# A change to a kernel

A Trainium2 kernel in raw Bass. Each change is traced through the code before it is run; then its result is given, and at the end why.

## The inputs

From the reference program:

~~~python
kernel_name = 'mk_flamingo_gated_d2_seqx_r8_3856e9'
~~~

The reference program's inputs, by name, type and shape:

~~~text
x: float32 [4, 256, 256]
ctx_512: float32 [4, 256, 64]
mask_SxS2_bk1: bool [256, 256]
mask_BxS2_bf0: bool [4, 256]
g_xattn: float32 [2]
g_ffn: float32 [2]
L0_xattn_Wq: float32 [64, 64]
L0_xattn_bq: float32 [64]
L0_xattn_Wk: float32 [64, 64]
L0_xattn_bk: float32 [64]
L0_ffn_router_w: float32 [8, 256]
L0_ffn_shared_gate: float32 [176, 256]
L0_ffn_shared_up: float32 [176, 256]
L0_ffn_shared_down: float32 [256, 176]
L0_ffn_w_gate: float32 [8, 176, 256]
L0_ffn_w_up: float32 [8, 176, 256]
L0_ffn_w_down: float32 [8, 256, 176]
L1_xattn_Wq: float32 [2048, 256]
L1_xattn_w_kc_q: float32 [16, 128, 192]
L1_xattn_w_kc_kv: float32 [16, 128, 64]
L1_xattn_W_qr: float32 [16, 192, 64]
L1_xattn_W_kr: float32 [16, 64, 64]
L1_xattn_Wo: float32 [256, 2048]
L1_ffn_Wr: float32 [256, 8]
L1_ffn_Wg: float32 [8, 256, 256]
L1_ffn_Wu: float32 [8, 256, 256]
L1_ffn_Wd: float32 [8, 256, 256]
~~~

## The kernel

This version passes the check below. Parts that the changes do not touch are left out, as marked.

~~~python
from contextlib import ExitStack
import numpy as np
import concourse.bass as bass
from concourse import mybir
ALU = mybir.AluOpType
ACT = mybir.ActivationFunctionType
F32 = mybir.dt.float32
F32R = mybir.dt.float32r
BF16 = mybir.dt.bfloat16
U8 = mybir.dt.uint8
U32 = mybir.dt.uint32
I32 = mybir.dt.int32
AX = mybir.AxisListType
P = 128
B, S, H = 4, 256, 256
T = S // P
HC = H // P
DC = 64
NE = 8
I0 = 176
J0 = NE * I0 // P
NH = 16
NP = NH // 2
KD, CQ, R = 128, 192, 64
# ... lines 25 to 32 left out
SORTED = NE + MORE
# ... lines 34 to 36 left out
def take(stage, n=1):
    while n != 0:
        if next(stage, "over") == "over":
            assert n is None
            return
        n = n and n - 1
def spread(a, n, b, m):
    for _, s in sorted([((i + 0.5) / n, 0) for i in range(n)] + [((i + 0.5) / m, 1) for i in range(m)]):
        take((a, b)[s])
def run_all(attn0, fold, keys, ffn0, attn1, ffn1_head, weights, plan, tiles):
    scores, fo, f, ks, a = attn0(), fold(), ffn0(0), keys(), None
    take(scores, 2)
    take(f)
    take(scores)
    take(f)
    take(fo)
    take(scores)
# ... lines 54 to 64 stand in the diff
    for b in range(B - 1):
        before, a = a, attn1(b)
        if before:
            take(before)
# ... lines 69 to 89 left out
        spread(a, NP + 1, f, 3)
        spread(a, 12, f, J0 + 1 - 3)
        spread(a, 2, f, NE + 2)
    before, a, heads, w, p, t = a, attn1(B - 1), [ffn1_head(b) for b in range(B)], weights(), plan(), tiles()
# ... lines 94 to 109 left out
    spread(a, 1 + NP + 1, w, 2)
# ... lines 111 to 118 left out
    for _ in range(3):
# ... lines 120 to 141 left out
def flamingo(nc, d, out):
    ctx = ExitStack()
    with ctx:
# ... lines 145 to 148 left out
        ident = sb("ident", [P, P])
# ... lines 150 to 157 left out
        bq0 = sb("bq0", [DC, 1])
        bk0 = sb("bk0", [DC, 1])
        SG = 2 * I0 + NE
        wr1 = sb("wr1", [P, HC, NE])
# ... lines 162 to 169 stand in the diff
        veps = sb("veps", [P, B, T])
        rstd = sb("rstd", [P, B, T])
        f = sb("f", [P, 2, T, H])
        fT = sb("fT", [P, 2, HC, S])
        fTb = sb("fTb", [P, HC, S], BF16)
# ... lines 175 to 180 left out
        at = sb("at", [P, T, 8], U32)
# ... lines 182 to 190 left out
        negm = sb("negm", [P, T, NH])
        negmT = sb("negmT", [NH // 2, S], F32R)
# ... lines 193 to 206 left out
        first = sb("first", [P, 2, NE])
# ... lines 208 to 222 left out
        owner = sb("owner", [1, MORE])
        w_at = sb("w_at", [1, 16], I32)
        fold_space = ExitStack()
        def folding(name, shape):
# ... lines 227 to 239 stand in the diff
        NXIN = 4
        Qm = sb("Qm", [P, 8, S], F32R)
        xin = Qm[:, 0:NXIN].bitcast(F32)
        xT = Qm[:, NXIN:8].rearrange("p (n a) s -> p n a s", n=2)
# ... lines 244 to 246 left out
        ctxn = passing("ctxn", [P, T, NH, DC])
        ctxs = passing("ctxs", [P, 2, NP, S], F32R)
        f2s = passing("f2s", [P, 2, HC * S], F32R)
        Qs = passing("Qs", [P, 2, NP, S], F32R)
        Mq = passing("Mq", [P, 2, HC, NH * DC], F32R)
        w_sgu = passing("w_sgu", [P, HC, SG])
        w_sd = passing("w_sd", [P, 2, H])
        NW, ND = HC * NE * I0, len(PIECES) * H
        late = passing("late", [P, 2 * NW + ND], BF16)
        wg0, wu0 = (late[:, n * NW:(n + 1) * NW].rearrange("p (c n) -> p c n", c=HC) for n in range(2))
# ... lines 257 to 266 left out
        gu_all = passing("gu_all", [P, J0 * 2 * S], BF16)
        gu = gu_all[:, :].rearrange("p (j a s) -> p j a s", j=J0, a=2)
# ... lines 269 to 275 left out
        egh = passing("egh", [P, 2 * J0 * S], BF16)
        egh32 = egh[:, :].bitcast(F32)
        eg, he = (egh[:, n * J0 * S:(n + 1) * J0 * S].rearrange("p (j s) -> p j s", j=J0) for n in range(2))
# ... lines 279 to 282 left out
        f3s = sb("f3s", [P, 2, HC * S], F32R)
# ... lines 284 to 291 left out
        def w1_gu(e, part, c):
            return (NE - 1 - e) * WE + (2 * part + c) * 512
        def w1_d(e, part, i):
            return (NE - 1 - e) * WE + 2048 + (2 * part + i) * H
        def w1_matrix(e, m, part):
            if m == 2:
                return W1[:, w1_d(e, part, 0):w1_d(e, part, 0) + IC * H].rearrange("p (c i) -> p c i", c=IC)
            at = w1_gu(e, part, 0)
            return W1[:, at:at + 1024].rearrange("p (c a i) -> p c a i", c=HC, a=2)[:, :, m]
        bank = [ctx.enter_context(nc.psum_tensor(f"bank{i}", [P, 512], F32)) for i in range(8)]
        def rows(bk):
            return bk[:].rearrange("p (t h) -> p t h", t=T)
# ... lines 304 to 310 stand in the diff
        ld_ga = [sem(f"ld_ga_{n}") for n in range(NGA)]
        ld_qm = [sem(f"ld_qm_{n}") for n in range(2)]
        zeroed = sem("zeroed")
# ... lines 314 to 317 left out
        S_ = {}
        for n in ("neg_half_set mask_f mask_sum var_eps rstd_ready "
                  "rope_step kT_ready k_hi k_split stats_done fx_ready f0_ready f2_ready f3_ready zero_set perm_set qk_sb qk_ready s0_ready "
# ... lines 321 to 327 stand in the diff
            S_[n] = sem(n)
        cnt = {}
        def done(ins, name, k=1):
            cnt[name] = cnt.get(name, 0) + k
            ins.then_inc(S_[name], k)
        def own(eng, name):
            eng.wait_ge(S_[name], cnt[name])
        def loaded(eng, *names):
            for n in names:
                eng.wait_ge(ld[n], n_ld[n])
        block = ctx.enter_context(nc.Block())
        def load(eng, dst, src, name):
            n_ld[name] += 16
            eng.dma_start(dst, src).then_inc(ld[name], 16)
        FILLS0 = J0 + NE
        def wait_fill0(pe, b, i):
            n = b * FILLS0 + i - 2
            if n >= 0:
                pb, k = divmod(n, FILLS0)
                if k < J0:
                    pe.wait_ge(S_["gu_sb"], pb * J0 + k + 1)
                else:
                    pe.wait_ge(S_["de_sb"], pb * NE + k - J0 + 1)
# ... lines 351 to 353 left out
        FILL_Q, FILL_S, FILL_ST, FILLS1 = 1, 5, 5 + NH, 5 + 2 * NH
        def bank1(b, i):
            return bank[5 + (b * FILLS1 + i) % 2]
        def wait_fill1(pe, b, i):
            n = b * FILLS1 + i - 2
            if n >= 0:
                pb, k = divmod(n, FILLS1)
# ... lines 361 to 363 left out
                elif k < FILL_S:
                    n = 4 * pb + k - FILL_Q + 1
                    pe.wait_ge(S_["q_split" if last else "q_full"], 2 * n if last else n)
                elif k < FILL_ST:
                    pe.wait_ge(S_["m_ready"], NH * pb + k - FILL_S + 1)
                else:
                    pe.wait_ge(S_["p_ready"], NH * pb + k - FILL_ST + 1)
# ... lines 371 to 373 left out
        def wait_full(eng, b, i):
            n = SPLITS * b + i - 2
            if n >= 0:
                pb, k = divmod(n, SPLITS)
# ... lines 378 to 384 left out
        def bank_v(b, pr):
            return bank[(7, 4)[pr % 2 if b < B - 1 else 0]]
# ... lines 387 to 393 left out
        def bank_s0(b):
            return bank[(2, 7)[b % 2]]
        def bank_k(n):
# ... lines 397 to 406 stand in the diff
            return bank[i % 2]
        def bank_g(i):
            return bank[2 + i % 2]
# ... lines 410 to 415 left out
        def w1_free(eng, e):
            if e < 5:
                eng.wait_ge(S_["w_used"], 8 * B)
            elif e == 5:
                eng.wait_ge(S_["q_ready"], 4 * B)
            else:
                eng.wait_ge(S_["sT_ready"], NH * B)
# ... lines 423 to 429 left out
        def _(sp):
            load(sp, cxT, d["cxT"], "attn0")
            load(sp, wq0[:], d["wq0T"], "attn0")
            load(sp, wk0[:], d["wk0T"], "attn0")
            load(sp, bq0[:], d["bq0"], "attn0")
            load(sp, bk0[:], d["bk0"], "attn0")
            xv = d["x"].rearrange("b (t p) h -> p b t h", p=P)
            for b in range(B):
                load(sp, x[:, b], xv[:, b], "x")
            load(sp, ident[:], d["ident"], "ident")
            load(sp, ids[:], d["ids"].to_broadcast([P, NE]), "ident")
            load(sp, w_sgu[:, :, 0:I0], d["sgT"].rearrange("(c p) n -> p c n", p=P), "shared")
            load(sp, w_sgu[:, :, I0:2 * I0], d["suT"].rearrange("(c p) n -> p c n", p=P), "shared")
# ... lines 443 to 456 stand in the diff
            load(sp, w_kv[:], d["kkv"], "kkv_wo")
# ... lines 458 to 464 stand in the diff
            load(sp, starts[:], d["starts"], "sort")
            load(sp, first[:], d["first"], "sort")
            sp.wait_ge(S_["zero_set"], 1)
            sp.dma_start(xs.rearrange("(n p) h -> p n h", p=P), zero[:, None, :].to_broadcast([P, SORTED, H])).then_inc(zeroed, 16)
            def load_w1(k):
                e, m = divmod(k, 3)
# ... lines 471 to 474 left out
            def queries_in(b, n):
                sp.wait_ge(S_["q_hi"], 8 * b + 2 * (n + 1))
                if n >= 2:
                    sp.wait_ge(S_["sT_ready"], NH * b + 4 * (n - 1))
                elif b:
                    sp.wait_ge(S_["sT_ready"], NH * b)
                for par in range(2):
                    at = 4 * (n % 2) + 2 * par
                    sp.dma_start(Qm[0:DC, at:at + 2].bitcast(F32),
                                 Qs[DC * par:DC * par + DC, par, 2 * n:2 * n + 2].bitcast(F32)).then_inc(ld_qm[n % 2], 16)
            def maxima_in(b, n):
                sp.wait_ge(S_["mT_sb"], 2 * b + n // 2 + 1)
                at = 4 * (n % 2)
                sp.dma_start(Qm[DC:DC + 1, at:at + 4].bitcast(F32), negmT[at:at + 4, None, :].bitcast(F32)).then_inc(ld_qm[n % 2], 16)
            def load_x(i):
                if i == 0:
                    sp.wait_ge(S_["perm_set"], 2)
                    sp.wait_ge(scattered, 16 * 2 * T * NS)
                    sp.wait_ge(S_["sT_ready"], NH * B)
# ... lines 494 to 544 left out
        def _(pool):
# ... lines 546 to 587 left out
            def gather():
                for par in range(2):
                    pool.wait_ge(y_out[par], 16 * ((SORTED + 1 - par) // 2))
# ... lines 591 to 638 left out
            for n, b in enumerate(LN_ORDER):
# ... lines 640 to 663 left out
                if n == B - 2:
                    pool.wait_ge(S_["s0_masked"], 2 * B)
                    load(pool, wd0, d["wd0T"].rearrange("n p h -> p n h"), "wd0")
            gather()
        @block.scalar
        def _(act):
            def attn0():
                loaded(act, "mask")
                done(act.activation(tgate[:], gates[:], ACT.Tanh), "act_const")
                loaded(act, "ident")
                done(act.activation(ident_b[:], ident[:], ACT.Copy), "act_const")
# ... lines 675 to 682 left out
                done(act.activation(Kl[DC:DC + 1, :], ident[DC:DC + 1, DC:DC + 1].to_broadcast([1, B * S]), ACT.Copy), "act_const")
                yield
            def ffn0(b):
# ... lines 686 to 690 left out
                done(act.activation(flat(fT[:, 0]), bank[0][:], ACT.Copy), "fT0_sb")
# ... lines 692 to 702 left out
                if b >= 1:
                    act.wait_ge(S_["w_used"], 8 * b)
                else:
                    act.wait_ge(S_["mask_sum"], B)
                done(act.activation(hsT[:, 0], bank[0][:, 0:S], ACT.Copy, scale=0.5), "hsT_sb")
                done(act.activation(hsT[0:I0 - P, 1], bank[0][0:I0 - P, S:2 * S], ACT.Copy, scale=0.5), "hsT_sb")
                yield
                if b == 0:
                    act.wait_ge(S_["s0_ready"], B)
                    act.wait_ge(S_["mask_f"], 2)
                    own(act, "act_const")
                if b >= 1:
                    act.wait_ge(S_["he_ready"], J0 * b)
                for j in range(J0):
                    act.wait_ge(S_["gu_ready"], b * J0 + j + 1)
                    done(act.activation(flat(gu[:, j]), bank0(b, j)[:], ACT.Copy), "gu_sb")
# ... lines 719 to 721 left out
                    done(act.activation(eg[:, j], eg[:, j], ACT.Copy, bias=1.0), "eg_ready")
                    yield
                yield
                for n in range(8):
                    m = 8 * b + n
                    act.wait_ge(S_["d_ready"], m + 1)
                    if m >= 2:
                        act.wait_ge(S_["cde_ready"], 2 * (m - 1))
                    done(act.activation(flat(de[:, m % 2]), bank0(b, J0 + n)[:], ACT.Copy), "de_sb")
# ... lines 731 to 734 left out
            def keys():
                yield
                for n in range(2):
                    act.wait_ge(S_["kT_ready"], n + 1)
                    for lo in (0, DC):
# ... lines 740 to 765 stand in the diff
                    done(act.activation(flat(Go[:, 0, 2 * n:2 * n + 2]), bank_go(n)[:], ACT.Copy), "g_hi")
                    yield
            def attn1(b):
                yield
# ... lines 770 to 772 left out
                done(act.activation(f2s[:, 0], bank1(b, 0)[:], ACT.Copy), "f2_hi")
                yield
                def copy_max(g):
# ... lines 776 to 779 left out
                    done(act.activation(negmT[:], bank[7][0:NP, g * S:(g + 1) * S], ACT.Copy), "mT_sb")
                for n in range(4):
                    act.wait_ge(S_["q_ready"], 4 * b + n + 1)
                    if b >= 1 and n == 0:
                        act.wait_ge(S_["sT_ready"], NH * b)
                    for par in range(2):
                        half = slice(DC * par, DC * par + DC)
                        done(act.activation(flat(Qs[half, par, 2 * n:2 * n + 2]), bank1(b, FILL_Q + n)[half, :], ACT.Copy), "q_hi")
                    if b < B - 1:
                        done(act.activation(wait_full(act, b, n), bank1(b, FILL_Q + n)[:], ACT.Copy), "q_full")
                    yield
                for k in range(NP):
                    if k == NP // 2:
                        copy_max(0)
# ... lines 794 to 800 stand in the diff
                        act.wait_ge(S_["sT_ready"], n + 1)
                        if n >= 3:
                            act.wait_ge(S_["pv_ready"], n - 2)
# ... lines 804 to 806 left out
                    if h >= 7 and (h - 7) % 4 == 0:
# ... lines 808 to 811 left out
                        done(act.activation(flat(ctxs[:, 0, 2 * k:2 * k + 2]), bank_c(b)[:], ACT.Copy), "cT_hi")
                        if b < B - 1:
                            done(act.activation(wait_full(act, b, 4 + k), bank_c(b)[:], ACT.Copy), "cT_full")
                    if h < NH + 3:
# ... lines 816 to 818 left out
            def ffn1_head(b):
# ... lines 820 to 823 left out
                else:
                    act.wait_ge(S_["w_used"], 8 * B)
                done(act.activation(flat(fT[:, 0]), bank_head(b)[:], ACT.Copy), "fT3_sb")
                if b == NS:
                    done(act.activation(f3s[:, 0], bank_head(b)[:], ACT.Copy), "f3_hi")
# ... lines 829 to 832 left out
            def weights():
                for e in range(NE):
                    w1_free(act, e)
                    for m in range(3):
                        k = 3 * e + m
                        w1_loaded(act, k)
                        done(act.activation(w1_matrix(e, m, 0), w_in[:, k % NWIN].rearrange("p (c i) -> p c i", c=IC), ACT.Copy), "w1_hi")
# ... lines 840 to 842 left out
            def tiles():
                def lead_x(i):
# ... lines 845 to 847 left out
                    done(act.activation(xT[:, i % 2, 0], bank_x(i)[:, 0:HC * P], ACT.Copy), "xT_hi")
# ... lines 849 to 851 left out
                for s in range(TILES + 3):
# ... lines 853 to 859 left out
                    if 2 <= s < SORTED + 2:
# ... lines 861 to 864 left out
                        done(act.activation(y[:, i % 2], bank_d(i)[:, 0:H], ACT.Copy), "y_sb")
                    if s + 2 < SORTED:
                        lead_x(s + 2)
                    if 1 <= s < TILES + 1:
# ... lines 869 to 872 left out
                        done(act.activation(hTs[:, i % 2, 0], bank_h(i), ACT.Copy), "hT1_hi")
# ... lines 874 to 877 left out
        def _(pe):
# ... lines 879 to 904 left out
            def ffn0(b):
                yield
                pe.wait_ge(S_["f0_ready"], 2 * (b + 1))
                if b == 0:
                    loaded(pe, "ident")
# ... lines 910 to 916 left out
                if b == 0:
                    loaded(pe, "shared")
                else:
                    pe.wait_ge(S_["y_sum"], b)
                    if b >= 2:
                        ctx_left(pe, 4 * (b - 1))
                for t in range(T):
                    for c in range(HC):
# ... lines 925 to 930 left out
                for t in range(T):
                    pe.transpose(bank[0][:, t * P:(t + 1) * P], hs[:, t, 0:P], ident[:])
                for t in range(T):
                    ins = pe.transpose(bank[0][0:I0 - P, S + t * P:S + (t + 1) * P], hs[:, t, P:I0], ident[:])
# ... lines 935 to 937 left out
                loaded(pe, "wg0", "wu0")
                for j in range(J0):
# ... lines 940 to 944 left out
                    for a, w in enumerate((wg0, wu0)):
                        for c in range(HC):
# ... lines 947 to 950 left out
                def weigh(n):
# ... lines 952 to 956 left out
                    pe.wait_ge(S_["cde_ready"], 2 * (m + 1))
                    for a in range(2):
                        ins = pe.matmul(o, ident_b[:], cde[:, m % 2, a], start=False, stop=(q == 3 and a == 1))
                    done(ins, "w_used")
                yield
                loaded(pe, "wd0")
                pe.wait_ge(S_["act_const"], 3)
                pe.wait_ge(S_["hsT_sb"], 2 * (b + 1))
                pe.wait_ge(S_["he_ready"], J0 * (b + 1))
                for n in range(8):
                    t, q = n // 4, n % 4
                    bk = wait_fill0(pe, b, J0 + n)
                    for a in range(2):
                        ps = [(i, j) for i, (e, j, _, _) in enumerate(PIECES) if e == 2 * q + a]
# ... lines 971 to 973 left out
                    done(ins, "d_ready")
# ... lines 975 to 978 left out
                    weigh(n)
                    yield
                yield
# ... lines 982 to 1046 stand in the diff
                        pe.wait_ge(S_["g_lo"], 1)
                    for j in range(2):
                        for par in range(2):
                            h = 2 * (2 * n + j) + par
                            ins = pe.matmul(bank_go(n)[par * DC:(par + 1) * DC, j * H:(j + 1) * H], w_kv[:, h], w_o[:, h],
                                            start=True, stop=True)
                    done(ins, "g_fold")
                    yield
            def output(b, t, pr):
                if (t, pr) == (0, 0):
                    pe.wait_ge(S_["cT_lo"], 4 * (b + 1))
                    pe.wait_ge(S_["ctx_ready"], NP * (b + 1))
                for k, (pc, pg) in enumerate(PARTS):
                    ins = pe.matmul(bank[4][:, t * H:(t + 1) * H], ctxs[:, pc, pr, t * P:(t + 1) * P], Go[:, pg, pr],
                                    start=(pr == 0 and k == 0), stop=(pr == NP - 1 and k == 2))
                if (t, pr) == (T - 1, NP - 1):
                    done(ins, "o_ready")
            def attn1(b):
                kb = slice(b * S, (b + 1) * S)
# ... lines 1066 to 1072 stand in the diff
                pe.wait_ge(S_["f2_lo"], b + 1)
                for n in range(4):
                    bk = wait_fill1(pe, b, FILL_Q + n)
                    for j in range(2):
                        pr = 2 * n + j
                        steps = [(c, pm, pf) for c in range(HC) for pm, pf in PARTS]
                        for k, (c, pm, pf) in enumerate(steps):
                            ins = pe.matmul(bk[:, j * S:(j + 1) * S], Mq[:, pm, c, pr * P:(pr + 1) * P],
# ... lines 1081 to 1083 left out
                def turn_max(g):
                    pe.wait_ge(S_["m_ready"], NH * b + NP * (g + 1))
                    if b and g == 0:
                        pe.wait_ge(S_["ctx_ready"], NP * b)
                    for t in range(T):
                        ins = pe.transpose(bank[7][0:NP, g * S + t * P:g * S + (t + 1) * P], negm[:, t, g * NP:(g + 1) * NP], ident[:])
                    done(ins, "mT_ready")
                for h in range(NH):
                    par, pr = h % 2, h // 2
                    bk = wait_fill1(pe, b, FILL_S + h)
                    pe.wait_ge(S_["q_split"], 8 * b + 2 * (pr // 2 + 1))
                    for t in range(T):
                        ins = pe.matmul(bk[:, t * S:(t + 1) * S], Qs[:, par, pr, t * P:(t + 1) * P], Kh[:, kb],
# ... lines 1097 to 1105 left out
                def scores_T(h):
                    par, pr = h % 2, h // 2
# ... lines 1108 to 1110 left out
                    for t in range(T):
                        o = bk[:, t * S:(t + 1) * S]
                        kt = slice(b * S + t * P, b * S + (t + 1) * P)
                        pe.matmul(o, Kh[:, kt], Qs[:, par, pr], start=True, stop=False)
                        ins = pe.matmul(o, Kl[0:DC + 1, kt], Qm[0:DC + 1, qm_at(h)], start=False, stop=True)
                    done(ins, "sT_ready")
                def values(h):
                    n = NH * b + h
# ... lines 1119 to 1124 left out
                    if h == 2:
                        if b == B - 1:
                            pe.wait_ge(S_["ctx_ready"], m)
                        elif b:
                            pe.wait_ge(S_["x3_ready"], b)
                    for t in range(T):
                        for lt in range(T):
                            at, frm = (h % 2 * T + t) * P, (b * T + lt) * (DC + 1)
                            ins = pe.matmul(bank_v(b, h // 2)[:, at:at + P], pT[:, n % 3, lt, t * P:(t + 1) * P], kv_all[:, frm:frm + P],
                                            start=(lt == 0), stop=(lt == 1))
                    done(ins, "pv_ready")
                def turn_ctx(k):
# ... lines 1137 to 1141 left out
                    elif b == B - 1:
# ... lines 1143 to 1145 left out
                    for j in range(2):
                        for t in range(T):
                            pr = 2 * k + j
# ... lines 1149 to 1208 left out
            def tiles():
                more = []
                def turn_x(i):
# ... lines 1212 to 1214 left out
                    elif i == 1:
                        pe.wait_ge(S_["de_sb"], NE * B)
# ... lines 1217 to 1221 left out
                def read_table():
                    pe.wait_ge(S_["table_ready"], 1)
                    _, vs = nc.values_load_multi_w_load_instructions(
# ... lines 1225 to 1232 left out
                def x_of(i, px, c):
                    if i < SORTED:
                        return xT[:, i % 2, px, c * P:(c + 1) * P]
                    at = c * S + (i - SORTED) % T * P
                    return f3s[:, px, at:at + P]
                def gate_up(i):
# ... lines 1239 to 1243 left out
                    if i == 0:
                        pe.wait_ge(S_["de_sb"], NE * B)
                    elif i == 1:
                        pe.wait_ge(S_["y_sum"], B)
# ... lines 1248 to 1290 left out
        def _(dve):
# ... lines 1292 to 1311 left out
            def attn0():
# ... lines 1313 to 1332 left out
                def add(b):
                    k = b % 2
                    dve.wait_ge(S_["exp0"], 2 * (b + 1))
                    dve.wait_ge(S_["act_const"], 1)
# ... lines 1337 to 1396 left out
            def choose(lgs, b):
# ... lines 1398 to 1409 left out
                done(dve.tensor_copy(at_f[:], at[:, :, 0:2]), "router_step")
# ... lines 1411 to 1423 left out
            def ffn0(b):
                if b:
                    dve.wait_ge(S_["fT0_ready"], b)
                    own(dve, "y_sum")
# ... lines 1428 to 1430 left out
                if b:
                    dve.wait_ge(S_["gu_ready"], J0 * b)
# ... lines 1433 to 1446 left out
                for j in range(J0):
                    dve.wait_ge(S_["eg_ready"], J0 * b + j + 1)
                    with nc.allow_low_precision(reason="the reference rounds each step of this sigmoid to bfloat16"):
                        done(dve.reciprocal(eg[:, j], eg[:, j]), "e1")
                    if b and j == 0:
                        dve.wait_ge(S_["d_ready"], NE * b)
# ... lines 1453 to 1455 left out
                    if j < J0 - 1:
                        yield
                own(dve, "e1")
                weigh_up(J0 - 1)
                yield
                for n in range(8):
# ... lines 1462 to 1464 left out
                    dve.wait_ge(S_["de_sb"], m + 1)
                    if m >= 2:
                        dve.wait_ge(S_["w_used"], m - 1)
                    for a in range(2):
                        done(dve.tensor_scalar(cde[:, m % 2, a], de[:, m % 2, a], comb[:, t, 2 * q + a:2 * q + a + 1], None, ALU.mult),
                             "cde_ready")
                yield
                yield
                dve.wait_ge(S_["w_used"], 8 * (b + 1))
                done(dve.tensor_tensor(f[:, 0], rows(bank[3]), f[:, 0], ALU.add), "y_sum")
                own(dve, "y_sum")
# ... lines 1476 to 1479 left out
            def keys():
                yield
                for n in range(2):
                    dve.wait_ge(S_["k_hi"], 2 * n + 2)
                    done(dve.tensor_tensor(Kl[0:DC, n * 512:(n + 1) * 512], bank_k(n)[0:DC, :],
# ... lines 1485 to 1494 stand in the diff
                    done(dve.tensor_tensor(flat(Go[:, 1, 2 * n:2 * n + 2]), bank_go(n)[:], flat(Go[:, 0, 2 * n:2 * n + 2]).bitcast(F32),
                                           ALU.subtract), "g_lo")
                    yield
# ... lines 1498 to 1502 left out
            def attn1(b):
# ... lines 1504 to 1508 left out
                done(dve.tensor_tensor(f2s[:, 1], bank1(b, 0)[:], f2s[:, 0].bitcast(F32), ALU.subtract), "f2_lo")
                yield
                for n in range(4):
# ... lines 1512 to 1514 left out
                    for par in range(2 if b == B - 1 else 0):
                        hi = slice(DC * par, DC * par + DC)
                        lo = slice(DC * (1 - par), DC * (1 - par) + DC)
                        done(dve.tensor_tensor(flat(Qs[lo, par, 2 * n:2 * n + 2]), pb[hi, :],
                                               flat(Qs[hi, par, 2 * n:2 * n + 2]).bitcast(F32), ALU.subtract), "q_split")
# ... lines 1520 to 1522 left out
                for h in range(NH):
                    dve.wait_ge(S_["s_ready"], NH * b + h + 1)
# ... lines 1525 to 1530 left out
                def split_ctx(k):
# ... lines 1532 to 1534 left out
                    done(dve.tensor_tensor(flat(ctxs[:, 1, 2 * k:2 * k + 2]), bank_c(b)[:],
                                           flat(ctxs[:, 0, 2 * k:2 * k + 2]).bitcast(F32), ALU.subtract), "cT_lo")
                for h in range(NH + 4):
                    if h >= 3 and h % 2 and h <= NH + 1:
                        pr = (h - 3) // 2
                        m = NP * b + pr
                        dve.wait_ge(S_["pv_ready"], 2 * (m + 1))
                        if b and pr == 0:
                            dve.wait_ge(S_["cT_ready"], 4 * b)
                        if b == 0 and pr == 0:
                            dve.wait_ge(S_["g_fold"], 4)
                        o = bank_v(b, pr)[:].rearrange("p (a t c) -> p a t c", a=2, t=T)
                        done(dve.reciprocal(rden[:, m % 2], o[:, :, :, DC]), "pv_step")
                        own(dve, "pv_step")
                        done(dve.tensor_tensor(ctxn[:, :, 2 * pr:2 * pr + 2].rearrange("p t a d -> p a t d"), o[:, :, :, 0:DC],
# ... lines 1550 to 1552 left out
                    if h == NH + 3:
                        split_ctx(3)
                    if h < NH + 3:
# ... lines 1556 to 1559 left out
            def ffn1_head(b):
# ... lines 1561 to 1563 left out
                elif b == NS:
                    own(dve, "y_sum")
                normalise(b, f3_of(b), "f3_ready")
                yield
                if b == NS:
                    dve.wait_ge(S_["f3_hi"], 1)
                    done(dve.tensor_tensor(f3s[:, 1], bank_head(b)[:], f3s[:, 0].bitcast(F32), ALU.subtract), "f3_lo")
# ... lines 1571 to 1617 left out
            def tiles():
# ... lines 1619 to 1623 left out
                def add(n):
                    bt, k = divmod(n, 2)
                    b, t = divmod(bt, T)
# ... lines 1627 to 1630 left out
                def add_dense(n):
                    e, t = divmod(n, T)
# ... lines 1633 to 1643 left out
                for s in range(TILES + 3):
# ... lines 1645 to 1657 left out
                    if 1 <= s < TILES + 1:
# ... lines 1659 to 1662 left out
                        done(dve.tensor_tensor(hTs[:, i % 2, 1], bank_h(i), hTs[:, i % 2, 0].bitcast(F32), ALU.subtract), "hT1_lo")
# ... lines 1664 to 1681 left out
def down_pieces(w_down):
    rows = w_down.transpose(0, 2, 1).reshape(J0, P, H)
    out = np.zeros((len(PIECES), P, H), w_down.dtype)
    for n, (_, j, lo, hi) in enumerate(PIECES):
        out[n, lo:hi] = rows[j, lo:hi]
    return out
def kernel(**inputs):
# ... lines 1689 to 1692 left out
    arrays = {
        "x": i["x"], "ctx_512": i["ctx_512"], "cxT": i["ctx_512"].reshape(B * S, DC).T,
        "mask_s": i["mask_SxS2_bk1"], "mask_k": i["mask_BxS2_bf0"].reshape(1, B * S),
        "g": np.stack([i["g_xattn"], i["g_ffn"]]),
        "wq0T": i["L0_xattn_Wq"].T, "wk0T": i["L0_xattn_Wk"].T,
        "bq0": i["L0_xattn_bq"].reshape(DC, 1), "bk0": i["L0_xattn_bk"].reshape(DC, 1),
        "sgT": i["L0_ffn_shared_gate"].T, "suT": i["L0_ffn_shared_up"].T, "rwT": i["L0_ffn_router_w"].T,
# ... lines 1700 to 1706 stand in the diff
        "kkv": i["L1_xattn_w_kc_kv"].transpose(1, 0, 2), "woT": i["L1_xattn_Wo"].T,
        "L1_ffn_Wr": i["L1_ffn_Wr"], "L1_ffn_Wg": i["L1_ffn_Wg"], "L1_ffn_Wu": i["L1_ffn_Wu"], "L1_ffn_Wd": i["L1_ffn_Wd"],
        "ident": np.eye(P, dtype=np.float32), "ids": np.arange(NE, dtype=np.float32)[None], "cos": cos, "sin": sin,
        "tri": np.broadcast_to(P * np.tril(np.ones((NE, NE), np.float32), -1), (P, NE, NE)),
        "steps": np.broadcast_to(P * np.arange(1, 2 * NS, dtype=np.float32), (P, 2 * NS - 1)),
        "starts": np.broadcast_to(P * np.arange(MORE, dtype=np.float32), (P, MORE)),
        "first": np.broadcast_to(P * np.stack([np.arange(NE, dtype=np.float32), NE - 1 - np.arange(NE, dtype=np.float32)]), (P, 2, NE)),
# ... lines 1714 to 1722 left out
~~~

## The check

Each version is built for the chip and then run in the instruction-level simulator with its race detector on. The run must end, and the outputs must be finite and agree with the reference within bounds. A version can fail by a data race, a semaphore race, a deadlock, NaN or inf, wrong values, a read of memory that it has not written, or a refusal by the build. The simulator fills memory that was never written with NaN and refuses most reads of bytes that still belong to an earlier tile.

## Change 1, to the kernel above

~~~diff
--- before.py
+++ after.py
@@ -54,11 +54,10 @@
     take(f)
     take(scores)
     take(f)
-    take(fo)
+    take(fo, 3)
     take(f)
     take(fo)
-    spread(f, J0 + 1, fo, 6)
-    take(fo, 2)
+    spread(f, J0 + 1, fo, 5)
     take(ks, None)
     spread(f, NE + 2, fo, 4)
     take(fo, None)
@@ -162,8 +161,7 @@
         Go = sb("Go", [P, 2, NP, H], F32R)
         probs = sb("probs", [P, 3 * T * S])
         pT = probs[:, :].rearrange("p (n t s) -> p n t s", n=3, t=T)
-        ea_s = [probs[:, n * 512:(n + 1) * 512] for n in range(2)]
-        eb_s = [probs[:, 1024 + n * H:1024 + (n + 1) * H] for n in range(2)]
+        As = [probs[:, n * 512:(n + 1) * 512] for n in range(2)]
         x = sb("x", [P, B, T, H])
         stats = sb("stats", [P, T, 6])
         mv = sb("mv", [P, B, T, 2])
@@ -227,13 +225,13 @@
             return fold_space.enter_context(nc.sbuf_tensor(name, shape, F32))
         w_q = folding("w_q", [P, NH, H])
         w_o = folding("w_o", [P, NH, H])
-        w_kq = folding("w_kq", [P, NH, CQ])
+        w_kqa = folding("w_kqa", [P, NH, KD])
+        w_kqb = folding("w_kqb", [P, NP, KD])
         w_qra = folding("w_qra", [P, NH, R])
         w_qrb = folding("w_qrb", [P, NP, R])
         w_kr = folding("w_kr", [P, NP, DC])
         w_kv = folding("w_kv", [P, NH, DC])
-        f_s = folding("f_s", [P, 2, H])
-        mt_s = folding("mt_s", [P, 2, H])
+        Bs = [folding(f"Bs{n}", [P, 512]) for n in range(2)]
         fold_space.close()
         NWIN = 4
         w_in = sb("w_in", [P, NWIN, IC * H])
@@ -304,7 +302,7 @@
         def flat(ap):
             return ap.rearrange("p a b -> p (a b)")
         ld = {n: sem("ld_" + n) for n in ("ident", "x", "cx", "attn0", "mask", "shared", "wg0", "wu0", "wd0",
-                                          "qr_kr", "kq_0", "kq_1", "wq_0", "wq_1", "kkv_wo", "ffn1", "sort")}
+                                          "qr", "kr", "kq_0", "kq_1", "wq_0", "wq_1", "kkv_wo", "ffn1", "sort")}
         n_ld = {n: 0 for n in ld}
         ld_w1 = [sem(f"ld_w1_{n}") for n in range(NWIN)]
         ld_xin = [sem(f"ld_xin_{n}") for n in range(NXIN)]
@@ -321,7 +319,7 @@
                   "s0_masked max0 exp0 attn0_step x1_ready x2_ready x3_ready half_set w1_hi w1_lo "
                   "fT0_ready fT2_ready fT3_ready fT0_sb f2_hi f2_lo q_full cT_full fT3_sb fTb_ready su_ready gu_ready gu_sb eg_exp eg_ready e1 he_ready "
                   "router_step router_sb router_exp th_ready hs_ready hsT_ready hsT_sb "
-                  "d_ready de_sb cde_ready w_used y_sum e_fold ea_sb eb_sb f_fold f_sb mt_fold mt_sb m_fold m_hi m_lo g_fold g_hi g_lo act_const "
+                  "d_ready de_sb cde_ready w_used y_sum a_fold a_sb b_fold b_sb m_fold m_hi m_lo g_fold g_hi g_lo act_const "
                   "q_ready q_hi q_split s_ready m_ready mT_ready mT_sb sT_ready p_ready pv_ready ctx_ready pv_step "
                   "cT_ready cT_hi cT_lo o_ready r1_ready chosen_ready rank_ready plan_step slots_ready table_ready wk_ready "
                   "xT_ready xT_hi xT_lo f3_hi f3_lo comb_ready gu1_ready t1_ready v1_ready h1_ready hT1_ready hT1_hi hT1_lo d1_ready y_sb acc_ready sum_ready").split():
@@ -397,10 +395,10 @@
             return bank[4 + n]
         def bank_go(n):
             return bank[(6, 7, 5)[n % 3]]
-        def fold_out():
-            return bank[7][:, 0:H].rearrange("p (c k) -> p c k", c=HC)
-        def m_of(part, pr):
-            return Mq[:, part, :, pr * P:(pr + 1) * P]
+        def bank_m(n):
+            return bank[6 + n % 2]
+        def m_of(part, n):
+            return Mq[:, part, n % 2, n // 2 * 512:(n // 2 + 1) * 512]
         def bank_c(b):
             return bank[0 if b < B - 1 else 4]
         def bank_x(i):
@@ -443,14 +441,14 @@
             load(sp, w_sgu[:, :, 2 * I0:SG], d["rwT"].rearrange("(c p) n -> p c n", p=P), "shared")
             load(sp, w_sd[:, 0, :], d["sdT"][0:P, :], "shared")
             load(sp, w_sd[0:I0 - P, 1, :], d["sdT"][P:I0, :], "shared")
+            load(sp, w_qra[:], d["qra"], "qr")
+            load(sp, w_qrb[:], d["qrb"], "qr")
             for g in range(2):
-                hs8 = slice(8 * g, 8 * g + 8)
-                load(sp, w_kq[:, hs8], d["kq"][:, hs8], f"kq_{g}")
-                load(sp, w_q[:, hs8], d["wq"][:, hs8], f"wq_{g}")
-                if g == 0:
-                    load(sp, w_qra[:], d["qra"], "qr_kr")
-                    load(sp, w_qrb[:], d["qrb"], "qr_kr")
-                    load(sp, w_kr[:], d["kr"], "qr_kr")
+                load(sp, w_kqa[:, 8 * g:8 * g + 8], d["kqa"][:, 8 * g:8 * g + 8], f"kq_{g}")
+                load(sp, w_kqb[:, 4 * g:4 * g + 4], d["kqb"][:, 4 * g:4 * g + 4], f"kq_{g}")
+            load(sp, w_kr[:], d["kr"], "kr")
+            for g in range(2):
+                load(sp, w_q[:, 8 * g:8 * g + 8], d["wq"][:, 8 * g:8 * g + 8], f"wq_{g}")
             load(sp, cx, d["ctx_512"].rearrange("b (t p) c -> p (b t) c", p=P), "cx")
             load(sp, cos, d["cos"].rearrange("(t p) c -> p t c", p=P), "cx")
             load(sp, sin, d["sin"].rearrange("(t p) c -> p t c", p=P), "cx")
@@ -458,7 +456,7 @@
             load(sp, w_o[:], d["woT"].rearrange("(h k) c -> k h c", k=KD), "kkv_wo")
             load(sp, wr1[:], d["L1_ffn_Wr"].rearrange("(c p) e -> p c e", p=P), "ffn1")
             sp.wait_ge(S_["g_fold"], 4)
-            sp.wait_ge(S_["m_fold"], NP)
+            sp.wait_ge(S_["m_fold"], 4)
             load(sp, perm_in[:], d["perm_c"], "sort")
             load(sp, tri[:], d["tri"], "sort")
             load(sp, steps[:], d["steps"], "sort")
@@ -740,26 +738,18 @@
                         done(act.activation(Kh[lo:lo + DC, n * 512:(n + 1) * 512], bank_k(n)[0:DC, :], ACT.Copy), "k_hi")
                     yield
             def fold():
-                for s in range(NP + 3):
-                    if s < NP:
-                        act.wait_ge(S_["e_fold"], s + 1)
-                        if s >= 2:
-                            act.wait_ge(S_["f_fold"], s - 1)
-                        done(act.activation(ea_s[s % 2], bank[4][:], ACT.Copy), "ea_sb")
-                        done(act.activation(eb_s[s % 2], bank[5][:, 0:H], ACT.Copy), "eb_sb")
-                    if s >= 3:
-                        act.wait_ge(S_["m_fold"], s - 2)
-                        done(act.activation(m_of(0, s - 3), fold_out(), ACT.Copy), "m_hi")
-                    if 1 <= s < NP + 1:
-                        act.wait_ge(S_["f_fold"], s)
-                        if s >= 3:
-                            act.wait_ge(S_["mt_fold"], s - 2)
-                        done(act.activation(f_s[:, (s - 1) % 2], bank[6][:, 0:H], ACT.Copy), "f_sb")
-                    if 2 <= s < NP + 2:
-                        act.wait_ge(S_["mt_fold"], s - 1)
-                        if s >= 4:
-                            act.wait_ge(S_["m_fold"], s - 3)
-                        done(act.activation(mt_s[:, (s - 2) % 2], bank[7][:, 0:H], ACT.Copy), "mt_sb")
+                for g in range(2):
+                    yield
+                    act.wait_ge(S_["a_fold"], g + 1)
+                    done(act.activation(As[g], bank[4][:], ACT.Copy), "a_sb")
+                    yield
+                for g in range(2):
+                    act.wait_ge(S_["b_fold"], g + 1)
+                    done(act.activation(Bs[g][:], bank[5][:], ACT.Copy), "b_sb")
+                    yield
+                for n in range(4):
+                    act.wait_ge(S_["m_fold"], n + 1)
+                    done(act.activation(m_of(0, n), bank_m(n)[:], ACT.Copy), "m_hi")
                     yield
                 for n in range(4):
                     act.wait_ge(S_["g_fold"], n + 1)
@@ -794,7 +784,7 @@
                     yield
                 yield
                 if b == 0:
-                    act.wait_ge(S_["f_fold"], NP)
+                    act.wait_ge(S_["b_fold"], 2)
                 for h in range(NH + 4):
                     if h < NH:
                         n = NH * b + h
@@ -982,65 +972,68 @@
             def keys():
                 yield
                 pe.wait_ge(S_["rope_step"], 6)
-                pe.wait_ge(S_["eb_sb"], NP)
+                pe.wait_ge(S_["b_sb"], 2)
                 for n in range(2):
                     for k in range(4):
                         ins = pe.transpose(bank_k(n)[0:DC, k * P:(k + 1) * P], kv[:, 4 * n + k, 0:DC], ident[:])
                     done(ins, "kT_ready")
                     yield
             def fold():
-                def both(first):
-                    return ((first + par, slice(DC * par, DC * par + DC)) for par in range(2))
-                def of_q(p):
-                    if p % 4 == 0:
-                        loaded(pe, f"kq_{p // 4}", f"wq_{p // 4}")
-                    if p:
-                        pe.wait_ge(S_["eb_sb"], p)
-                    for h, half in both(2 * p):
-                        pe.matmul(bank[4][:, (h % 2) * H:(h % 2 + 1) * H], w_kq[:, h, 0:P], w_q[:, h], start=True, stop=True)
-                    for h, half in both(2 * p):
-                        ins = pe.matmul(bank[5][half, 0:H], w_kq[:, h, P:CQ], w_q[:, h], start=True, stop=True)
-                    done(ins, "e_fold")
-                def of_r(p):
-                    if p == 0:
-                        loaded(pe, "qr_kr")
-                    pe.wait_ge(S_["eb_sb"], p + 1)
-                    if p:
-                        pe.wait_ge(S_["f_sb"], p)
-                    for h, half in both(2 * p):
-                        pe.matmul(bank[6][half, 0:H], w_qra[:, h], ea_s[p % 2][:, (h % 2) * H:(h % 2 + 1) * H], start=True, stop=False)
-                        ins = pe.matmul(bank[6][half, 0:H], w_qrb[half, p], eb_s[p % 2][half], start=False, stop=True)
-                    done(ins, "f_fold")
-                def of_d(p):
-                    pe.wait_ge(S_["f_sb"], p + 1)
-                    if p == 0:
+                def half(h):
+                    return slice(DC * (h % 2), DC * (h % 2) + DC)
+                def of_r(q):
+                    g = q // 2
+                    if q == 0:
+                        loaded(pe, "qr")
+                    if q % 2 == 0:
+                        loaded(pe, f"kq_{g}")
+                        if g:
+                            pe.wait_ge(S_["a_sb"], g)
+                    for h in range(4 * q, 4 * q + 4):
+                        o = bank[4][half(h), h // 2 % 4 * KD:(h // 2 % 4 + 1) * KD]
+                        pe.matmul(o, w_qra[:, h], w_kqa[:, h], start=True, stop=False)
+                        ins = pe.matmul(o, w_qrb[half(h), h // 2], w_kqb[half(h), h // 2], start=False, stop=True)
+                    if q % 2:
+                        done(ins, "a_fold")
+                def of_d(g):
+                    if g == 0:
+                        loaded(pe, "kr")
+                    else:
+                        pe.wait_ge(S_["b_sb"], g)
+                    pe.wait_ge(S_["a_sb"], g + 1)
+                    for h in range(8 * g, 8 * g + 8):
+                        ins = pe.matmul(bank[5][:, h % 8 * DC:(h % 8 + 1) * DC], As[g][half(h), h // 2 % 4 * KD:(h // 2 % 4 + 1) * KD],
+                                        w_kr[half(h), h // 2], start=True, stop=True)
+                    done(ins, "b_fold")
+                def of_q(n):
+                    g, c = divmod(n, 2)
+                    if c == 0:
+                        loaded(pe, f"wq_{g}")
+                        pe.wait_ge(S_["b_sb"], g + 1)
+                    if n == 1:
                         pe.wait_ge(S_["s0_masked"], 2 * B - 1)
-                    else:
-                        pe.wait_ge(S_["m_lo"], p)
-                    for h, half in both(2 * p):
-                        ins = pe.matmul(bank[7][half, 0:H], w_kr[half, p], f_s[half, p % 2], start=True, stop=True)
-                    done(ins, "mt_fold")
-                def turn(p):
-                    pe.wait_ge(S_["mt_sb"], p + 1)
-                    for c in range(HC):
-                        ins = pe.transpose(bank[7][:, c * P:(c + 1) * P], mt_s[:, p % 2, c * P:(c + 1) * P], ident[:])
+                    elif n >= 2:
+                        pe.wait_ge(S_["m_lo"], n - 1)
+                    for h in range(8 * g, 8 * g + 8):
+                        at = h % 8 * DC
+                        to = min(at + 2 * DC, 8 * DC)
+                        ins = pe.matmul(bank_m(n)[:, at:to], w_q[:, h, c * P:(c + 1) * P], Bs[g][:, at:to], start=True, stop=True)
                     done(ins, "m_fold")
-                for s in range(NP + 3):
-                    if s < NP:
-                        of_q(s)
-                    if s >= 3:
-                        turn(s - 3)
-                    if 1 <= s < NP + 1:
-                        of_r(s - 1)
-                    if 2 <= s < NP + 2:
-                        of_d(s - 2)
+                for q in range(4):
+                    of_r(q)
+                    yield
+                for g in range(2):
+                    of_d(g)
+                    yield
+                for n in range(4):
+                    of_q(n)
                     yield
                 loaded(pe, "kkv_wo")
                 for n in range(4):
                     if n == 0:
-                        pe.wait_ge(S_["f_sb"], NP)
+                        pe.wait_ge(S_["m_lo"], 3)
                     elif n == 1:
-                        pe.wait_ge(S_["m_lo"], NP)
+                        pe.wait_ge(S_["m_lo"], 4)
                     elif n == 2:
                         pe.wait_ge(S_["k_split"], 2)
                     elif n == 3:
@@ -1066,7 +1059,7 @@
                 yield
                 pe.wait_ge(S_["f2_ready"], 2 * (b + 1))
                 if b == 0:
-                    pe.wait_ge(S_["m_lo"], NP)
+                    pe.wait_ge(S_["m_lo"], 4)
                     pe.wait_ge(S_["g_lo"], 4)
                 transpose_f(wait_fill1(pe, b, 0), f[:, 1], "fT2_ready")
                 yield
@@ -1485,10 +1478,11 @@
                                            Kh[0:DC, n * 512:(n + 1) * 512].bitcast(F32), ALU.subtract), "k_split")
                     yield
             def fold():
-                for s in range(NP + 3):
-                    if s >= 3:
-                        dve.wait_ge(S_["m_hi"], s - 2)
-                        done(dve.tensor_tensor(m_of(1, s - 3), fold_out(), m_of(0, s - 3).bitcast(F32), ALU.subtract), "m_lo")
+                for _ in range(6):
+                    yield
+                for n in range(4):
+                    dve.wait_ge(S_["m_hi"], n + 1)
+                    done(dve.tensor_tensor(m_of(1, n), bank_m(n)[:], m_of(0, n).bitcast(F32), ALU.subtract), "m_lo")
                     yield
                 for n in range(4):
                     dve.wait_ge(S_["g_hi"], n + 1)
@@ -1700,7 +1694,8 @@
         "sdT": i["L0_ffn_shared_down"].T,
         "wg0T": i["L0_ffn_w_gate"].reshape(NE * I0, H).T, "wu0T": i["L0_ffn_w_up"].reshape(NE * I0, H).T,
         "wd0T": down_pieces(i["L0_ffn_w_down"]),
-        "wq": i["L1_xattn_Wq"].reshape(NH, KD, H).transpose(1, 0, 2), "kq": i["L1_xattn_w_kc_q"].transpose(1, 0, 2),
+        "wq": i["L1_xattn_Wq"].reshape(NH, KD, H).transpose(1, 0, 2), "kqa": i["L1_xattn_w_kc_q"][:, :, 0:P].transpose(2, 0, 1),
+        "kqb": i["L1_xattn_w_kc_q"][:, :, P:CQ].reshape(NP, 2, KD, R).transpose(1, 3, 0, 2).reshape(P, NP, KD),
         "qra": i["L1_xattn_W_qr"][:, 0:P].transpose(1, 0, 2),
         "qrb": i["L1_xattn_W_qr"][:, P:CQ].reshape(NP, 2, R, R).transpose(1, 2, 0, 3).reshape(P, NP, R),
         "kr": i["L1_xattn_W_kr"].reshape(NP, 2, DC, R).transpose(1, 3, 0, 2).reshape(P, NP, DC),
~~~

### Trace

1. Hunks in order.
   - `run_all`: `fo` takes change, 15 steps to 14.
   - `As` replaces `ea_s`/`eb_s` in `probs`.
   - Fold space: `w_kqa`, `w_kqb` and `Bs` replace `w_kq`, `f_s` and `mt_s`.
   - `ld`: `qr` and `kr` replace `qr_kr`.
   - Semaphores: `a_fold a_sb b_fold b_sb` replace seven names.
   - `bank_m` is bank 6 or 7, and `m_of` takes four blocks of 512.
   - Loads are reordered; sp's `m_fold` wait drops from NP to 4.
   - ACT, PE and DVE `fold` are rewritten: banks 4 (A), 5 (B), 6/7 (M).
   - ACT `attn1` waits `b_fold`; PE `keys` waits `b_sb`; PE `attn1` waits `m_lo` 4.
   - Host arrays `kqa` and `kqb` replace `kq`.

2. Do the generator steps agree? PE yields 4 (`of_r`) + 2 (`of_d`) + 4 (`of_q`) + 4 (output fold) = 14. ACT yields 2·2 + 2 + 4 + 4 = 14. DVE yields 6 + 4 + 4 = 14. `run_all` takes 1 + 3 + 1 + 5 = 10 before `ks`, then 4, then `take(fo, None)`. All three reach the M phase at step 7.

3. Is there a wait cycle?
   - PE step 3 (`of_r(2)`) waits `a_sb` 1. ACT posts it in its own step 2, in the same `take(fo, 3)`, after `a_fold` 1 from PE step 2.
   - PE step 5 needs `a_sb` 1; step 6 needs `b_sb` 1 and `a_sb` 2. ACT steps 4 and 5 provide them.
   - Step 8 needs `s0_masked` 7. The old code wanted that at its third fold step, so the demand is now later.
   - Step 9 needs `m_lo` 1 and step 10 needs `m_lo` 2, posted by DVE steps 7 and 8.
   
   Every producer precedes its consumer.

4. Is the algebra the same?
   - `kqa` is `[cq, h, kd]` for cq 0..127. `kqb` puts par·64 + r on partitions with `[pair, kd]`.
   - `of_r`: lhsT `w_qra[:, h]` is `[128, 64]` and rhs is `[128, 128]`, giving A_h `[64 r, 128 kd]`. The second matmul adds the last 64 cq rows.
   - `of_d`: A_h is `[64, 128]` as lhsT and `w_kr` is `[64 r, 64 d]`, giving B_h `[128 kd, 64 d]`.
   - `of_q`: `w_q` chunk `[128 kd, 128]` with B_h gives `[128 of H, 64 d]`.
   - For n = 3, g = 1 and c = 1: columns land at `Mq[:, part, 1, 512:1024]`, that is h·64 + d. The old layout pr·128 + par·64 + d is the same index.
   
   The values agree up to rounding.

5. `of_q` writes `at:to`, 128 columns for a 64-column head. For h = 0 the columns are 0:128; for h = 1 they are 64:192, with `start=True`, so the surplus is overwritten. For h = 7 `to` is min(576, 512) = 512. All these matmuls have K = 128, and the Trainium skill's TensorE page says MATMULs complete in program order, so the last writer is right. `Bs[g]` is full before it is read, since `b_sb` g+1 is waited.

6. Accumulation bits in bank 4: head 0 opens and closes on partitions 0-63 before head 1 opens on 64-127. Head 2's `start=True` clears only bits of finished columns. No open group is interrupted.

7. Bank handover against ACT and DVE.
   - Bank 4 for g = 1 waits `a_sb` 1. Bank 5 for g = 1 waits `b_sb` 1. Bank 6 at n = 2 waits `m_lo` 1, which follows `m_hi` 1.
   - Output fold n = 0 takes bank 6 after `m_lo` 3, n = 1 takes bank 7 after `m_lo` 4, n = 2 takes bank 5 after `k_split` 2, and n = 3 returns to bank 6 after `g_lo` 1.
   - Keys take banks 4 and 5 after `b_sb` 2. `of_d(1)` had waited `a_sb` 2, so bank 4 is drained too.
   - Bank 7's first M write waits `s0_masked` 7, the value the old code used. The mask lines are left out.

8. SBUF reuse. `w_kqa` is 8192 bytes and `w_kqb` 4096, equal to the old 12288; `Bs` is 2·2048, equal to `f_s` plus `mt_s`. Later tensors keep their offsets. sp's overwrite waits `m_fold` 4 and `g_fold` 4, after the last reads of `w_q`, `Bs` and `w_o`. `pT` reuses `probs` after `b_fold` 2, the last read of `As`. One wait moves: within `fold`, nothing ahead of `m_hi` 1 waits `s0_masked` 7 any longer. It would matter only if nothing outside `fold` keeps that order and `Mq` shares bytes with an attention-0 buffer, and the lines of `passing` are left out.

9. Loads: `kq_g` collects two DMAs and `loaded` waits the full 32. `qr` also has two. `kr` and `wq_g` are each awaited before first use. Semaphores fall by three names and gain one load, so no limit is approached.

10. Which PE array rows does each new matmul use? In `of_d`, the lhsT is `As[g][half(h), ...]` and the rhs `w_kr[half(h), h // 2]`. Head 0 is K = 64 on rows 0-63; head 1 is K = 64 on rows 64-127. They are therefore different row tiles. The output is `bank[5][:, h % 8 * DC:(h % 8 + 1) * DC]`, all 128 partitions: head 0 writes columns 0:64 of bank 5 and head 1 writes 64:128, in the same four quadrants.

11. Does anything order head 0's write before head 1's? `of_d(0)` waits `kr` and `a_sb` 1 before its loop; `done(ins, "b_fold")` comes only after the eighth matmul. Between the matmuls there is no wait. The Trainium skill's PSUM page warns that two TensorE writes from different row tiles of one tiling mode into one bank × quadrant raise a collision, and that software must synchronise them. Its TensorE page states that matmuls on distinct row groups run concurrently, with starts a few nanoseconds apart. Completion in program order does not keep the writes apart in time.

12. Did the replaced code do this? Old `of_d` wrote `bank[7][half, 0:H]`, so rows 0-63 went to partitions 0-63 and rows 64-127 to 64-127, in different quadrants. Its `of_q` had K = 128 throughout. New `of_r` keeps the diagonal placement: `w_qrb[half(h)]` into `bank[4][half(h)]`. Only `of_d` sends both row halves into all quadrants of one bank, eight heads in alternation, twice. That is an unordered PSUM bank conflict on every schedule.

13. Weighing: the counts, algebra, handovers and space close. The remaining fault is the alternating row tiles in bank 5 inside `of_d`, first met at heads 0 and 1 of g = 0, before anything later could fail. The doubt is whether the detector models row-tile concurrency within TensorE or treats that queue as one ordered stream; in the latter case the version would pass. The forecast is a bank conflict, with substantial weight left for a pass.

Verdict before the run: it fails with a data race (chance of passing: 46 in 100).

### Result

The version failed with a data race.

~~~text
PsumBankConflict: PSUM bank conflict (core 0): PE WRITE(bank5) and the earlier PE WRITE(bank5) both use PSUM bank 5, partitions 0-31, and nothing orders them: the earlier instruction is PE instruction #61 and engine PE is only synchronized with PE instructions through #40. PSUM collision: two Tensor Engine matmuls from different row tiles (stationary operands at SBUF partitions 0 and 64, tiling mode 64x128) write the same PSUM bank quadrant (partitions 0-127 and 0-127) without ordering. The PE array runs different row tiles of one tiling mode concurrently; on trn2 this is NRT error 1004 (PSUM_COLLISION) at 4 or more fp32 columns per matmul and silently wrong sums at 1-2 columns.
Prior Instruction I-1977 :  PE Matmult wait:S[a_sb]>=1 out=[dt.float32@bank5_set:[[512, 128], [1, 64]]] in=[dt.float32@w_kr_set:[[512, 64], [1, 64]], dt.float32@probs_set:[[1536, 64], [1, 128]]] start_tensor_calc=True stop_tensor_calc=True tile_size=(64, 128) tile_position=(0, 0) 
Current Instruction I-1978 :  PE Matmult out=[dt.float32@bank5_set+64:[[512, 128], [1, 64]]] in=[dt.float32@w_kr_set+32768:[[512, 64], [1, 64]], dt.float32@probs_set+98304:[[1536, 64], [1, 128]]] start_tensor_calc=True stop_tensor_calc=True tile_size=(64, 128) tile_position=(64, 0) 
~~~

## Trying a fix

Steps 10 to 12 found this fault. I-1977 and I-1978 are heads 0 and 1 of `of_d(0)`, row tiles (0, 0) and (64, 0), both on bank 5. The repair must put a completion wait between the even and the odd heads of each group.

~~~diff
--- before.py
+++ after.py
@@ -745,5 +745,5 @@
                     yield
                 for g in range(2):
-                    act.wait_ge(S_["b_fold"], g + 1)
+                    act.wait_ge(S_["b_fold"], 2 * (g + 1))
                     done(act.activation(Bs[g][:], bank[5][:], ACT.Copy), "b_sb")
                     yield
@@ -785,5 +785,5 @@
                 yield
                 if b == 0:
-                    act.wait_ge(S_["b_fold"], 2)
+                    act.wait_ge(S_["b_fold"], 4)
                 for h in range(NH + 4):
                     if h < NH:
@@ -1002,8 +1002,11 @@
                         pe.wait_ge(S_["b_sb"], g)
                     pe.wait_ge(S_["a_sb"], g + 1)
-                    for h in range(8 * g, 8 * g + 8):
-                        ins = pe.matmul(bank[5][:, h % 8 * DC:(h % 8 + 1) * DC], As[g][half(h), h // 2 % 4 * KD:(h // 2 % 4 + 1) * KD],
-                                        w_kr[half(h), h // 2], start=True, stop=True)
-                    done(ins, "b_fold")
+                    for par in range(2):
+                        if par:
+                            own(pe, "b_fold")
+                        for h in range(8 * g + par, 8 * g + 8, 2):
+                            ins = pe.matmul(bank[5][:, h % 8 * DC:(h % 8 + 1) * DC], As[g][half(h), h // 2 % 4 * KD:(h // 2 % 4 + 1) * KD],
+                                            w_kr[half(h), h // 2], start=True, stop=True)
+                        done(ins, "b_fold")
                 def of_q(n):
                     g, c = divmod(n, 2)
~~~

Each row tile now finishes its four heads before the other starts, and `b_sb` 1 separates the groups. `b_fold` reaches 4, so ACT waits 2 and 4, and the `pT` guard waits 4; the new PE waits at 1 and 3 are met by PE's own earlier matmuls. The remaining risk is a hidden second fault. A pass is likely. Chance of passing: 82 in 100.

The patched version passed the check.

The run confirms that the completion wait between the even and the odd heads removes the conflict in both groups; the patched version was not run on a chip. This is a cure, and all of the change's layout stays. It gives up any overlap of the two row halves in `of_d`. "The repair must put a completion wait" is too strong: separate banks for the even and the odd heads would also do. Separate quadrants would need another layout, since each `of_d` output covers all 128 partitions.

## Why change 1 failed

The deciding rule is on the Trainium skill's PSUM page: different row tiles of one tiling mode may not write one bank × quadrant at the same time, and software must order them. Before the change, the row halves of `of_d` wrote separate quadrants through `bank[7][half, 0:H]`.

A chip would be harmed as well: at 64 fp32 columns per matmul the page's measurement gives error 1004. This kernel was not run on one.

The trace in hindsight. The forecast was right. Steps 10 and 11 decided it, with "They are therefore different row tiles" and no wait between heads 0 and 1. Step 12 rightly found the old protection.

The result settles the doubt in step 13: the detector does model row-tile concurrency inside the PE queue. Steps 7 and 8 rested on left-out lines for the `s0_masked` waits and the `passing` layout. In the patched version too, only n = 1 in `of_q` waits `s0_masked`.

To carry over. When a change lets matmuls of one tiling mode use different row tiles, such as K = 64 matmuls on partitions 0-63 and 64-127, check where the row tiles write: without ordering they need different PSUM banks or different quadrants, since disjoint columns of one bank are not enough.
